# A change to a kernel

A Trainium2 kernel in Tile. Each change is traced through the code before it is run; then its result is given, and at the end why.

## The inputs

From the reference program:

~~~python
kernel_name = 'mk_metaformer_d4_conv_nhwc128_228c95'
~~~

The reference program's inputs, by name, type and shape:

~~~text
x: float32 [4, 64, 128, 128]
L0_conv_k_spec: float32 [1, 8, 16, 9, 2]
L0_conv_k_sw: float32 [1, 8]
L0_conv_k_sb: float32 [8]
L0_conv_q_spec: float32 [1, 8, 16, 9, 2]
L0_conv_q_sw: float32 [1, 8]
L0_conv_q_sb: float32 [8]
L0_conv_v_spec: float32 [1, 8, 16, 9, 2]
L0_conv_v_sw: float32 [1, 8]
L0_conv_v_sb: float32 [8]
L0_conv_p_spec: float32 [8, 1, 32, 17, 2]
L0_conv_p_sw: float32 [8, 1]
L0_conv_p_sb: float32 [1]
L0_conv_m1_spec: float32 [1, 1, 32, 17, 2]
L0_conv_m1_sw: float32 [1, 1]
L0_conv_m1_sb: float32 [1]
L0_conv_m2_spec: float32 [1, 1, 32, 17, 2]
L0_conv_m2_sw: float32 [1, 1]
L0_conv_m2_sb: float32 [1]
L0_conv_n1_g: float32 [1]
L0_conv_n1_b: float32 [1]
L0_conv_an_g: float32 [1]
L0_conv_an_b: float32 [1]
L0_conv_n2_g: float32 [1]
L0_conv_n2_b: float32 [1]
L0_conv_mo_g: float32 [1]
L0_conv_mo_b: float32 [1]
L0_ffn_W: float32 [128, 128]
L0_ffn_V: float32 [128, 128]
L0_ffn_gamma: float32 [128]
L0_ffn_beta: float32 [128]
L1_conv_enc_w: float32 [256, 128]
L1_conv_enc_b: float32 [256]
L1_conv_dec_w: float32 [128, 256]
L1_conv_dec_b: float32 [128]
L1_ffn_router_w: float32 [128, 8]
L1_ffn_router_b: float32 [8]
L1_ffn_expert_w: float32 [8, 128, 128]
L1_ffn_expert_b: float32 [8, 128]
L2_conv_ln_g: float32 [64]
L2_conv_ln_b: float32 [64]
L2_conv_in_proj_w: float32 [256, 64]
L2_conv_conv_w: float32 [128, 1, 4]
L2_conv_conv_b: float32 [128]
L2_conv_x_proj_w: float32 [36, 128]
L2_conv_dt_proj_w: float32 [128, 4]
L2_conv_dt_proj_b: float32 [128]
L2_conv_A_log: float32 [128, 16]
L2_conv_D: float32 [128]
L2_conv_out_proj_w: float32 [64, 128]
L2_conv_fc1_w: float32 [512, 128]
L2_conv_fc1_b: float32 [512]
L2_conv_fc2_w: float32 [128, 512]
L2_conv_fc2_b: float32 [128]
L2_ffn_W: float32 [128, 128]
L2_ffn_V: float32 [128, 128]
L2_ffn_gamma: float32 [128]
L2_ffn_beta: float32 [128]
L3_conv_gcn_weight: float32 [1024, 1024]
L3_conv_gcn_bias: float32 [1024]
L3_conv_gcn_q_w: float32 [256, 1024]
L3_conv_gcn_q_b: float32 [256]
L3_conv_gcn_k_w: float32 [256, 1024]
L3_conv_gcn_k_b: float32 [256]
L3_conv_gcn_v_w: float32 [1024, 1024]
L3_conv_gcn_v_b: float32 [1024]
L3_conv_q_w: float32 [256, 1024]
L3_conv_q_b: float32 [256]
L3_conv_k_w: float32 [256, 1024]
L3_conv_k_b: float32 [256]
L3_conv_v_w: float32 [1024, 1024]
L3_conv_v_b: float32 [1024]
L3_ffn_gate_w: float32 [64, 128]
L3_ffn_gate_b: float32 [64]
L3_ffn_weight1: float32 [64, 129, 512]
L3_ffn_weight2: float32 [64, 513, 128]
~~~

## The kernel

This version passes the check below. Parts that the changes do not touch are left out, as marked.

~~~python
import math
from contextlib import ExitStack
import numpy as np
import concourse.bass as bass
import concourse.tile as tile
from concourse import mybir
from concourse.masks import make_identity
F32 = mybir.dt.float32
I32 = mybir.dt.int32
U32 = mybir.dt.uint32
I16 = mybir.dt.int16
U8 = mybir.dt.uint8
BF16 = mybir.dt.bfloat16
AF = mybir.ActivationFunctionType
ALU = mybir.AluOpType
AX = mybir.AxisListType
PSUM = bass.MemoryType.PSUM
DRAM = bass.MemoryType.DRAM
P = 128
# ... lines 20 to 25 stand in the diff
        nc = self.nc
        pool = ctx.enter_context(tc.tile_pool(name="env", bufs=1))
        self.cells = pool
        self.scratch = ctx.enter_context(tc.tile_pool(name="scratch", bufs=4))
        self.ident = pool.tile([P, P], F32, name="ident")
        make_identity(nc, self.ident)
# ... lines 32 to 37 left out
def rsqrt(env, out, var, eps):
# ... lines 39 to 42 left out
    nc.scalar.activation(out, var, AF.Sqrt, bias=e)
    nc.vector.reciprocal(out, out)
    nc.vector.scalar_tensor_tensor(t, var, e, out, ALU.add, ALU.mult)
    nc.vector.scalar_tensor_tensor(t, t, -0.5, out, ALU.mult, ALU.mult)
    nc.vector.scalar_tensor_tensor(out, t, 1.5, out, ALU.add, ALU.mult)
def row_stats(env, pool, x, n, tag):
# ... lines 49 to 59 left out
    mean, sq = st[:, :, :, 1], st[:, :, :, 2]
    nc.vector.tensor_sub(d, mean[:, :, 0], mean[:, :, 1])
    nc.vector.tensor_add(mv[:, :, 0], mean[:, :, 0], mean[:, :, 1])
    nc.vector.tensor_add(mv[:, :, 1], sq[:, :, 0], sq[:, :, 1])
# ... lines 64 to 78 left out
def l0_constants():
    n = np.arange(128)
    kx = np.concatenate([np.arange(16), np.arange(-16, 0)])
    ky = np.arange(17)
    c = {}
    th = 2 * np.pi * np.outer(n, kx) / 128
    fx = np.concatenate([np.cos(th), -np.sin(th)], 1) / 128
    k64 = np.arange(-32, 32)
    e = np.einsum("hk,wk->wh", np.exp(2j * np.pi * np.outer(np.arange(64), k64) / 64),
                  np.exp(-2j * np.pi * np.outer(n, k64) / 128)) / 128
    c["fx"] = np.concatenate([fx, e.real, e.imag], 1)
    ph = 2 * np.pi * np.outer(n, ky) / 128
    co, si = np.cos(ph) / 128, np.sin(ph) / 128
    c["fy"] = np.stack([np.concatenate([co, -si], 1), np.concatenate([si, co], 1)], 1)
    f = np.zeros((128, 2, 2, KR))
    f[:, 0, 0, 0:17], f[:, 0, 0, 32:49] = co, -si
    f[:, 0, 1, 0:17], f[:, 0, 1, 32:49] = si, co
    f[:, 1, 0, 0:17], f[:, 1, 0, 32:49] = -si, -co
    f[:, 1, 1, 0:17], f[:, 1, 1, 32:49] = co, -si
    c["fk"] = f
    k33 = np.arange(33)
    s = np.where((k33 == 0) | (k33 == 32), 1.0, math.sqrt(2.0))
    p3 = 2 * np.pi * np.outer(n, k33) / 128
    co, si = np.cos(p3) * s, np.sin(p3) * s
# ... lines 103 to 118 stand in the diff
    gam[8, 0] = 2.0
    c["gam"] = 64.0 * gam.reshape(144)
    m = np.full((128, 128), -1e30)
    m[:64, :64] = 0
# ... lines 123 to 130 stand in the diff
    s = pool.tile([n, 16, 9, 2], F32, name=tag)
    nc.vector.tensor_copy(s.rearrange("p a b r -> p (a b r)"), w.rearrange("p a b r -> p (a b r)"))
    for r, op in ((0, ALU.add), (1, ALU.subtract)):
        t = pool.tile([n, 7], F32, name=tag + "_t%d" % r)
        nc.vector.tensor_tensor(t, w[:, 1:8, 0, r], w[:, 15:8:-1, 0, r], op)
        nc.vector.tensor_scalar(s[:, 1:8, 0, r], t, 0.5, None, ALU.mult)
# ... lines 137 to 140 left out
def l0_conv(env, x, out, tscr, prm, cst):
    nc, tc = env.nc, env.tc
    KCH = ((0, 11), (11, 22), (22, 32))
    with ExitStack() as ctx:
        cp = ctx.enter_context(tc.tile_pool(name="l0cst", bufs=1))
        dram = ctx.enter_context(tc.tile_pool(name="l0d", bufs=1, space=DRAM))
# ... lines 147 to 150 left out
        fx = const(cp, "fx", [P, 192])
# ... lines 152 to 160 left out
        modes = [dram.tile([KR, 64, P], F32, name="modes%d" % g) for g in range(2)]
        with ExitStack() as mctx:
            def pool(name, bufs, **kw):
                return mctx.enter_context(tc.tile_pool(name=name, bufs=bufs, **kw))
            mp, gp, ap, bp = pool("l0modes", 1), pool("l0g", 2), pool("l0a", 1), pool("l0b", 2)
            psum = pool("l0ps", 2, space=PSUM)
            pst = pool("l0pt", 1, space=PSUM)
            fy = const(mp, "fy", [P, 2, 34])
            fg = const(mp, "fg", [P, 2, 64])
            def forward(g):
# ... lines 171 to 175 left out
                for s0 in range(0, P, NB):
                    xt = bp.tile([P, NB, C], F32, name="xt")
                    nc.sync.dma_start(xt, x[i0 + s0 : i0 + s0 + NB].rearrange("t w c -> w t c"))
# ... lines 179 to 183 left out
                    nc.vector.tensor_mul(rv[:, s0 : s0 + NB], mv[:, :, 1], rs)
                    nc.vector.tensor_mul(rv[:, s0 : s0 + NB], rv[:, s0 : s0 + NB], rs)
                    tt = bp.tile([P, NB, C], F32, name="tt")
                    for j in range(NB):
                        if j % 8 in (0, 3, 6):
                            nc.scalar.activation(
                                tt[:, j, :], xt[:, j, :], AF.Identity, bias=nb[:, j : j + 1], scale=rs[:, j : j + 1]
# ... lines 191 to 195 left out
                    nc.gpsimd.dma_start(tscr[i0 + s0 : i0 + s0 + NB].rearrange("t w c -> w t c"), tt)
                    yb = bp.tile([P, NB, P], F32, name="yb")
                    for j in range(0, NB, 2):
                        p1 = psum.tile([P, 2, 192], F32, name="p1")
                        for k in range(2):
                            nc.tensor.matmul(p1[:, k, :], tt[:, j + k, :], fx, start=True, stop=True)
                        nc.scalar.copy(ylow[:, s0 + j : s0 + j + 2, :], p1[:, :, 0:64])
                        nc.scalar.copy(yb[:, j : j + 2, :], p1[:, :, 64:192])
                    p2 = psum.tile([P, NB, 32], F32, name="p2")
                    for k in range(2):
                        for r in range(2):
                            nc.tensor.matmul(
                                p2[64 * k : 64 * k + 64], fg[:, r, :],
                                yb[:, :, 64 * r + 32 * k : 64 * r + 32 * k + 32], start=(r == 0), stop=(r == 1),
                            )
                    nc.vector.tensor_copy(rr[:, :, s0 : s0 + NB], p2.rearrange("k t h -> k h t"))
                alpha = gp.tile([P, P], F32, name="alpha")
                pa = pst.tile([P, P], F32, name="pg")
                nc.tensor.matmul(pa, env.mean_w, rv, start=True, stop=True)
                rsqrt(env, alpha, pa, env.eps5)
                nc.vector.tensor_scalar(alpha, alpha, sc["n1_g"], None, ALU.mult)
                pa = pst.tile([P, P], F32, name="pg")
                nc.tensor.transpose(pa, alpha, env.ident)
                acol = gp.tile([P, 1], F32, name="acol")
                nc.vector.tensor_copy(acol, pa[:, 0:1])
                c32 = gp.tile([P, 32, 34], F32, name="c32")
                for k0, k1 in KCH:
# ... lines 223 to 226 left out
                    nc.scalar.activation(c32[:, k0:k1, :], p3[:, 0 : k1 - k0, :], AF.Copy, scale=acol)
# ... lines 228 to 237 left out
            first = forward(0)
# ... lines 239 to 249 left out
            with tc.tile_pool(name="l0w", bufs=1) as wp:
                col = {}
                for k in ("q_sw", "k_sw", "v_sw", "p_sw", "v_sb"):
                    col[k] = wp.tile([8, 1], F32, name="c_" + k)
                    a = prm[k]
                    a = a.rearrange("a b -> (a b)") if len(a.shape) == 2 else a
                    nc.sync.dma_start(col[k], a.unsqueeze(1))
                gam = wp.tile([8, 144], F32, name="gam")
                nc.sync.dma_start(gam, cst["l0c_gam"].partition_broadcast(8))
                sym = {}
                for k in "qkv":
                    w = wp.tile([8, 16, 9, 2], F32, name="w_" + k)
                    nc.sync.dma_start(w.rearrange("h a b r -> h (a b r)"),
                                      prm[k + "_spec"].rearrange("i o a b r -> (i o) (a b r)"))
                    sym[k] = symmetrize(nc, wp, w, "s_" + k)
                for k, d, dst in (("q", dqk[0], wqk[0]), ("k", dqk[1], wqk[1])):
                    t = wp.tile([8, 2, 144], F32, name="t_" + k)
                    one = wp.tile([1, 2, 144], F32, name="one_" + k)
                    s = sym[k].rearrange("h a b r -> h (a b) r")
                    nc.vector.tensor_scalar(t[:, 0, :], s[:, :, 0], col[k + "_sw"], None, ALU.add)
                    nc.vector.tensor_copy(t[:, 1, :], s[:, :, 1])
                    nc.vector.memset(one[:, 1, :], 0.0)
                    if k == "q":
                        nc.vector.tensor_mul(t, t, gam.unsqueeze(1).to_broadcast([8, 2, 144]))
                        nc.vector.tensor_copy(one[:, 0, :], gam[0:1])
                    else:
                        nc.vector.memset(one[:, 0, :], 1.0)
                    nc.sync.dma_start(d[0:8], t)
                    nc.sync.dma_start(d[8:9], one)
# ... lines 279 to 281 left out
                v2 = wp.tile([8, 2, 32, 17], F32, name="v2")
# ... lines 283 to 307 left out
                t0 = wp.tile([8, 1], F32, name="t0")
                nc.vector.tensor_add(t0, p[:, 0, 0:1], col["p_sw"])
                t0b = wp.tile([8, P], F32, name="t0b")
                nc.vector.tensor_scalar(t0, t0, col["v_sb"], None, ALU.mult)
                nc.vector.tensor_copy(t0b, t0.to_broadcast([8, P]))
                one8 = wp.tile([8, 1], F32, name="one8")
# ... lines 314 to 318 left out
            def attention(g, c32, ghigh, acol):
# ... lines 320 to 323 left out
                cr = c16[:, 0].rearrange("p a b -> p (a b)").unsqueeze(1).to_broadcast([P, 9, 144])
                ci = c16[:, 1].rearrange("p a b -> p (a b)").unsqueeze(1).to_broadcast([P, 9, 144])
# ... lines 326 to 338 left out
                for h in (8, 0, 1, 2, 3, 4, 5, 6, 7):
                    qk = []
                    for src in (qt, kt):
                        flat = src[:, h].rearrange("p r m -> p (r m)")
                        pt = psum.tile([96, 3, P], F32, name="p1")
# ... lines 344 to 346 left out
                        nc.scalar.copy(t, pt)
                        qk.append(t)
                    psc = psum.tile([P, P], F32, name="p2")
# ... lines 350 to 359 left out
                def head(h):
# ... lines 361 to 365 left out
                    m2 = bp.tile([P, 32, 17], F32, name="m2")
                    for o, a, b, op in ((f[:, :, 0:17], cre, cim, ALU.subtract), (f[:, :, 17:34], cim, cre, ALU.add)):
                        nc.vector.tensor_mul(o, a, em[:, 0])
                        nc.vector.tensor_mul(m2, b, em[:, 1])
                        nc.vector.tensor_tensor(o, o, m2, op)
                    return f
                nc.vector.tensor_add(att, att, mask.unsqueeze(1).to_broadcast([P, 8, P]))
                mx = ap.tile([P, 8], F32, name="mx")
                nc.vector.tensor_reduce(mx, att, AX.X, ALU.max)
                nc.vector.tensor_sub(att, att, mx.unsqueeze(2).to_broadcast([P, 8, P]))
# ... lines 376 to 378 left out
                nc.vector.tensor_mul(att, att, mx.unsqueeze(2).to_broadcast([P, 8, P]))
# ... lines 380 to 387 left out
                for h in range(8):
                    pt = psum.tile([P, P], F32, name="p1")
                    nc.tensor.transpose(pt, att[:, h, :], env.ident)
                    aT = bp.tile([P, P], F32, name="aT")
                    nc.scalar.copy(aT, pt)
# ... lines 393 to 395 left out
                om = ap.tile([P, 2, 32, KR], F32, name="om")
                nc.gpsimd.memset(om, 0.0)
                for (k0, k1), o in zip(KCH, po):
                    u = o[:, 0 : k1 - k0, :]
                    nc.vector.tensor_copy(om[:, 0, k0:k1, 0:17], u[:, :, 0:17])
                    nc.scalar.copy(om[:, 0, k0:k1, 32:49], u[:, :, 17:34])
# ... lines 402 to 407 left out
                for r in range(2):
                    for k0 in range(0, 32, 4):
                        pt = psum.tile([KR, 4, P], F32, name="p1")
                        for j in range(4):
                            nc.tensor.transpose(pt[:, j, :], om[:, r, k0 + j, :], env.ident)
                        lc = bp.tile([KR, 4, P], F32, name="lc")
                        (nc.scalar.copy if (k0 // 4) % 2 else nc.vector.tensor_copy)(lc, pt)
                        nc.gpsimd.dma_start(modes[g][:, 32 * r + k0 : 32 * r + k0 + 4, :], lc)
                pt = psum.tile([P, P], F32, name="p1")
                nc.tensor.transpose(pt, ah, env.ident)
                nc.vector.scalar_tensor_tensor(mix[g], pt, acol, env.ident, ALU.mult, ALU.add)
            attention(0, *first)
# ... lines 420 to 435 stand in the diff
                    nc.vector.tensor_scalar(w[q : q + 1, 1:16], t[q : q + 1], 0.5, None, ALU.mult)
                    nc.vector.tensor_scalar(
                        w[q : q + 1, 31:16:-1], t[q : q + 1], 0.5 if r == 0 else -0.5, None, ALU.mult
# ... lines 439 to 446 stand in the diff
            k[n] = cp.tile([P, 1], F32, name=n)
            if a:
                nc.vector.scalar_tensor_tensor(k[n], sc[a], sc[b], sc[c], ALU.mult, ALU.add)
                nc.vector.tensor_mul(k[n], k[n], k["first"])
            else:
                nc.vector.tensor_mul(k[n], sc[c], k["first"])
        k["s1"] = cp.tile([P, 1], F32, name="s1")
        nc.vector.tensor_mul(k["s1"], sc["m1_sw"], k["first"])
        k["c0"] = cp.tile([P, 1], F32, name="c0")
        nc.vector.tensor_add(k["c0"], sc["an_b"], sc["mo_b"])
        for g in range(2):
            i0 = g * P
            with tc.tile_pool(name="l0y", bufs=1) as yp:
                y = yp.tile([P, P, C], F32, name="y")
                with tc.tile_pool(name="l0t", bufs=1) as tp, tc.tile_pool(name="l0tp", bufs=3, space=PSUM) as psum:
# ... lines 462 to 464 left out
                    for c0 in range(0, C, 4):
                        pm = psum.tile([P, 4, P], F32, name="pm")
                        for j in range(4):
                            nc.tensor.matmul(pm[:, j, :], tk[:, :, c0 + j], mix[g], start=True, stop=True)
                        eng = nc.scalar.copy if (c0 // 4) % 2 else nc.vector.tensor_copy
                        eng(y[:, :, c0 : c0 + 4].rearrange("w t c -> w c t"), pm)
# ... lines 471 to 482 stand in the diff
            st = sm.tile([P, NB, 2, 3], F32, name=tag + "_st")
            for j in range(NB):
                nc.vector.bn_stats(st[:, j].rearrange("p s k -> p (s k)"), v[:, j, :])
            ps = ps1.tile([P, NB], F32, name="stat")
            for s in range(2):
                nc.tensor.matmul(ps, k["half_w"], st[:, :, s, 1], start=(s == 0), stop=(s == 1))
            mu = small(tag + "_mu")
            nc.scalar.copy(mu, ps)
            d = sm.tile([P, NB, 2], F32, name=tag + "_d")
            nc.vector.tensor_sub(d, st[:, :, :, 1], ps.unsqueeze(2).to_broadcast([P, NB, 2]))
            nc.vector.tensor_mul(d, d, d)
            nc.vector.scalar_tensor_tensor(d, st[:, :, :, 2], 1.0 / 64, d, ALU.mult, ALU.add)
            var = ps1.tile([P, NB], F32, name="stat")
            for s in range(2):
                nc.tensor.matmul(var, k["half_w"], d[:, :, s], start=(s == 0), stop=(s == 1))
# ... lines 498 to 560 stand in the diff
            rsqrt(env, ka, var, env.eps5)
            nc.vector.tensor_scalar(ka, ka, sc["an_g"], None, ALU.mult)
            nc.vector.tensor_mul(va, var, ka)
            nc.vector.tensor_mul(va, va, ka)
            rsqrt(env, kn, va, env.eps5)
# ... lines 566 to 578 stand in the diff
            def conv1(t0, pb):
                for j in range(4):
# ... lines 581 to 597 stand in the diff
            nc.vector.tensor_scalar(g2, g2, sc["mo_g"], None, ALU.mult)
            nc.vector.tensor_mul(mu2, mu2, g2)
            nc.vector.scalar_tensor_tensor(kb, kb, k["c0"], mu2, ALU.add, ALU.subtract)
            for j in range(NB):
                nc.vector.scalar_tensor_tensor(
                    xt[:, j, :], yt[:, j, :], ka[:, j : j + 1], xt[:, j, :], ALU.mult, ALU.add
                )
                nc.scalar.activation(
                    z2[:, j, :], z2[:, j, :], AF.Identity, bias=kb[:, j : j + 1], scale=g2[:, j : j + 1]
                )
            nc.vector.tensor_add(z2, z2, xt)
            nc.gpsimd.dma_start(out[i0 + s0 : i0 + s0 + NB].rearrange("t w c -> w t c"), z2)
RNN_L, RNN_K, RNN_TOL = 64, 16, 1e-6
def l1_constants():
    return {"l1c_rowend": np.asarray(ROW0[1:] + [1 << 20], np.float32),
            "l1c_diag": np.ascontiguousarray(np.diag(np.arange(1, W + 1)).reshape(W * W), np.int32)}
def rnn_ffn(env, x, out, w, vt, gamma, beta):
    nc, tc = env.nc, env.tc
    T = H * W
    L, NCH = RNN_L, T // RNN_L
    with tc.tile_pool(name="rc", bufs=1) as cp, tc.tile_pool(name="rw", bufs=3) as sb:
# ... lines 619 to 625 left out
        nc.sync.dma_start(gm, gamma.unsqueeze(1))
        nc.sync.dma_start(bt, beta.unsqueeze(1))
        wt = cp.tile([P, P], F32, name="wt")
        st = cp.tile([P, NI // 4, 6], F32, name="st")
        bias = cp.tile([P, 1], F32, name="bias")
# ... lines 631 to 633 left out
        def inputs(psum, stats):
            for i in range(0, NI, 4):
# ... lines 636 to 644 left out
                nc.scalar.copy(dst, pt.rearrange("c t w -> c (t w)"))
# ... lines 646 to 649 left out
        def step(zp, t, prev, put):
            for b in range(0, B, 2):
# ... lines 652 to 655 left out
                put(z, b)
        def sigmoid(dst, z):
            nc.scalar.activation(dst, z, AF.Sigmoid, bias=bias)
# ... lines 659 to 664 left out
        with tc.tile_pool(name="rp", bufs=2, space=PSUM) as psum:
            pw = psum.tile([P, P], F32, name="pw")
            nc.tensor.transpose(pw, w_sb, env.ident)
            nc.scalar.copy(wt, pw)
# ... lines 669 to 674 left out
            nc.vector.tensor_mul(bias, mv[:, 0:1], k)
            nc.vector.tensor_sub(bias, bt, bias)
# ... lines 677 to 679 left out
            nc.scalar.copy(wt, pw)
        bad = cp.tile([1, 1], I32, name="bad")
        with tc.tile_pool(name="rz", bufs=4, space=PSUM) as zp:
            state = None
            for t in range(L - RNN_K, L):
                new = sb.tile([P, B, NCH], F32, name="warm")
                def put(z, b):
                    if t < L - 1:
                        sigmoid(new[:, b : b + 2, :], z)
                    else:
                        sigmoid(start[:, b : b + 2, 1:NCH], z[:, :, 0 : NCH - 1])
                step(zp, t, None if state is None else lambda b: state[:, b : b + 2, :], put)
# ... lines 692 to 700 left out
            m1 = cp.tile([1, 1], F32, name="m1")
            nc.vector.tensor_reduce(m1, pm, AX.X, ALU.max)
            nc.vector.tensor_scalar(bad, m1, RNN_TOL * RNN_TOL, None, ALU.is_gt)
        flag = nc.values_load(bad[0:1, 0:1], min_val=0, max_val=1, skip_runtime_bounds_check_because="it is a comparison")
        with tc.If(flag > 0):
            with tc.For_i(0, NCH - 1, 1):
                with tc.tile_pool(name="rp", bufs=2, space=PSUM) as psum, tc.tile_pool(
                    name="rz", bufs=4, space=PSUM
# ... lines 709 to 714 left out
        with tc.tile_pool(name="rt", bufs=3, space=PSUM) as tp:
# ... lines 716 to 724 left out
def pair_chunks(t, half, flip):
# ... lines 726 to 728 left out
    lo = v[:, :, 0, :]
    out = []
    if half >= SORT_CH:
        for a in range(n // (2 * half)):
            for b in range(0, half, SORT_CH):
                out.append((lo[:, a : a + 1, b : b + SORT_CH], hi[:, a : a + 1, b : b + SORT_CH]))
    else:
        m = SORT_CH // half
        for a in range(0, n // (2 * half), m):
            out.append((lo[:, a : a + m, :], hi[:, a : a + m, :]))
# ... lines 739 to 748 left out
def l1_sort(env, dscr, pk):
    nc, tc = env.nc, env.tc
    n = W * W
    with tc.tile_pool(name="sk", bufs=1) as kp, tc.tile_pool(name="st", bufs=3) as sb:
        for g in range(2):
# ... lines 754 to 761 left out
            for half, flip in sort_network(n):
                for (a, b), (ia, ib) in zip(pair_chunks(key, half, flip), pair_chunks(idx, half, flip)):
# ... lines 764 to 770 left out
                    nc.scalar.copy(ti, ia)
                    lo = tmp(F32, "lo", a)
                    nc.vector.tensor_tensor(lo, a, b, ALU.min)
                    nc.vector.tensor_tensor(b, a, b, ALU.max)
                    nc.scalar.copy(a, lo)
# ... lines 776 to 787 left out
            for half, flip in sort_network(n):
                for a, b in pair_chunks(key, half, flip):
                    lo = tmp(F32, "lo", a)
                    nc.vector.tensor_tensor(lo, a, b, ALU.min)
                    nc.vector.tensor_tensor(b, a, b, ALU.max)
                    nc.scalar.copy(a, lo)
# ... lines 794 to 801 left out
SEG, TIES = 256, 64
# ... lines 803 to 825 left out
def l1_ranks(env, dscr, pk, masks, tables):
# ... lines 827 to 830 left out
    with ExitStack() as ctx:
        kp = ctx.enter_context(tc.tile_pool(name="sk", bufs=1))
        mp = ctx.enter_context(tc.tile_pool(name="sm", bufs=3))
        sb = ctx.enter_context(tc.tile_pool(name="sb", bufs=2))
        psum = ctx.enter_context(tc.tile_pool(name="sp", bufs=1, space=PSUM))
# ... lines 836 to 849 left out
        first = kp.tile([P, 2], F32, name="first")
        nc.vector.tensor_copy(first, image)
        one = kp.tile([P, TIES], F32, name="one")
        nc.vector.memset(one, 1.0)
# ... lines 854 to 869 left out
        def sort_stage(g, i, old, new):
            p, k = stages[i]
            lo, hi = merge_pairs(old, p, k)
            nlo, nhi = merge_pairs(new, p, k)
            m = mp.tile([P, NSORT // 2], U8, name="turned")
            nc.vector.tensor_tensor(shaped(m, i), lo, hi, ALU.is_gt)
            nc.scalar.dma_start(masks[g][:, starts[i] : starts[i] + counts[i]], m[:, 0 : counts[i]])
            nc.vector.tensor_tensor(nlo, lo, hi, ALU.min)
            nc.vector.tensor_tensor(nhi, lo, hi, ALU.max)
            if k < p:
                o = old.rearrange("q (a c) -> q a c", c=2 * p)
                w = new.rearrange("q (a c) -> q a c", c=2 * p)
                nc.scalar.copy(w[:, :, 0:k], o[:, :, 0:k])
                nc.scalar.copy(w[:, :, 2 * p - k : 2 * p], o[:, :, 2 * p - k : 2 * p])
        def back_stage(g, i):
# ... lines 885 to 887 left out
            lo, hi = merge_pairs(ranks[g], p, k)
            mv = shaped(m, i)
            for part in merge_halves(p, k):
                part = (slice(None),) + part
                l, h, t = lo[part], hi[part], mv[part]
# ... lines 893 to 895 left out
                nc.scalar.copy(kv, l)
# ... lines 897 to 907 left out
        def finish(g, ta, tb):
            r = ranks[g]
            rf = ta
            nc.scalar.copy(rf, r)
# ... lines 912 to 918 left out
            for s in range(2):
                nc.scalar.activation(pt[:, :, s], r, AF.Identity, bias=base[:, s : s + 1])
# ... lines 921 to 928 left out
            cp = sb.tile([P, NSORT // SEG, 8], I32, name="cp")
# ... lines 930 to 952 left out
            nc.vector.tensor_tensor(
                cmp, f.unsqueeze(2).to_broadcast([P, TIES, W]), rowend.unsqueeze(1).to_broadcast([P, TIES, W]),
# ... lines 955 to 968 left out
            nc.vector.tensor_scalar(where, pos[:, 0, :], first[:, 0:1], first[:, 1:2], ALU.add, ALU.subtract)
            nc.vector.tensor_mul(where, where, tied)
            nc.vector.tensor_scalar(where, where, first[:, 1:2], None, ALU.add)
            wi = kp.tile([P, TIES], I32, name="wi%d" % g)
            nc.vector.tensor_copy(wi, where)
            run = sb.tile([P, TIES], F32, name="run")
            nc.vector.tensor_scalar(more, more, -1.0, 1.0, ALU.mult, ALU.add)
            nc.vector.tensor_tensor_scan(run, one, more, 0.0, ALU.mult, ALU.add)
# ... lines 977 to 981 left out
            nc.vector.tensor_tensor(
                before, pf.unsqueeze(1).to_broadcast([P, n2, n2]), pf.unsqueeze(2).to_broadcast([P, n2, n2]), ALU.is_lt
# ... lines 984 to 988 left out
            nc.vector.tensor_add(rk, rk, twice.unsqueeze(1).to_broadcast([P, 2, TIES]))
# ... lines 990 to 995 left out
            for t in range(TIES):
                nc.gpsimd.indirect_dma_start(
                    out=pk[g], out_offset=bass.IndirectOffsetOnAxis(ap=wi[:, t : t + 1], axis=0),
# ... lines 999 to 1017 left out
        m1 = kp.tile([1, 1], F32, name="m1")
        nc.vector.tensor_reduce(m1, pm, AX.X, ALU.max)
        mi = env.cells.tile([1, 1], I32, name="mi")
        nc.vector.tensor_copy(mi, m1)
# ... lines 1022 to 1024 left out
def normed_transposed(env, sb, psum, x, n, eps, tag):
# ... lines 1026 to 1029 left out
    for i in range(0, n, 4):
# ... lines 1031 to 1033 left out
        nc.scalar.copy(yt[:, i : i + 4, :], pt)
    return y, yt
def l1_distances(env, x, dscr):
    nc, tc = env.nc, env.tc
    with tc.tile_pool(name="dc", bufs=1) as cp, tc.tile_pool(name="ds", bufs=3) as sb, tc.tile_pool(
        name="dp", bufs=2, space=PSUM
    ) as psum:
        ones = cp.tile([P, P], F32, name="ones")
        nc.vector.memset(ones, 1.0)
        dv = dscr.rearrange("t (n m) -> n t m", n=W)
        for i in range(0, NI, 4):
# ... lines 1045 to 1051 left out
            nc.vector.tensor_mul(dg, pg, env.ident.unsqueeze(1).to_broadcast([P, 4, P]))
# ... lines 1053 to 1055 left out
            nc.tensor.matmul(pr, ones, dg, start=True, stop=True)
# ... lines 1057 to 1061 left out
def l1_layer(env, x, out, dscr, pk, masks, cv, ff, tables):
# ... lines 1063 to 1065 left out
    NB, E = 8, 8
    with tc.tile_pool(name="ec", bufs=1) as cp, tc.tile_pool(name="es", bufs=2) as sb, tc.tile_pool(
        name="ep", bufs=1, space=PSUM
    ) as psum, tc.tile_pool(name="ep2", bufs=2, space=PSUM) as ps2:
# ... lines 1070 to 1083 left out
        nc.vector.tensor_copy(ebb, eb.unsqueeze(2).to_broadcast([P, 2, P]))
# ... lines 1085 to 1100 left out
        ones = cp.tile([P, 1], F32, name="ones")
        nc.vector.memset(ones, 1.0)
        pv16 = [t[0 : P * W * W, :].rearrange("(t n m) o -> n t (m o)", t=P, n=W) for t in pk]
        for i in range(0, NI, NB):
# ... lines 1105 to 1114 left out
            nc.vector.tensor_add(xt, xt, cst.unsqueeze(1).to_broadcast([P, NB, C]))
            for j0 in range(0, NB, 4):
# ... lines 1117 to 1121 left out
                nc.scalar.activation(wT, pt, AF.Ln, scale=1.0 / (W * W))
                pw = psum.tile([P, 4], F32, name="pl")
                for j in range(4):
                    nc.tensor.matmul(pw[:, j : j + 1], wT[:, j, :], ones, start=True, stop=True)
# ... lines 1126 to 1131 left out
                nc.scalar.copy(v, pv)
# ... lines 1133 to 1143 left out
            nc.vector.tensor_add(e, pl, rb.unsqueeze(1).to_broadcast([P, NB, E]))
            mx = sb.tile([P, NB], F32, name="mx")
            nc.vector.tensor_reduce(mx, e, AX.X, ALU.max)
            nc.vector.tensor_sub(e, e, mx.unsqueeze(2).to_broadcast([P, NB, E]))
            nc.scalar.activation(e, e, AF.Exp)
            sm = sb.tile([P, NB], F32, name="sm")
            nc.vector.tensor_reduce(sm, e, AX.X, ALU.add)
            nc.vector.reciprocal(sm, sm)
            nc.vector.tensor_mul(e, e, sm.unsqueeze(2).to_broadcast([P, NB, E]))
            ei = e.unsqueeze(3).to_broadcast([P, NB, E, E])
            ej = e.unsqueeze(2).to_broadcast([P, NB, E, E])
            gt = sb.tile([P, NB, E, E], F32, name="gt")
            eq = sb.tile([P, NB, E, E], F32, name="eq")
            nc.vector.tensor_tensor(gt, ej, ei, ALU.is_gt)
            nc.vector.tensor_tensor(eq, ej, ei, ALU.is_equal)
            nc.vector.tensor_mul(eq, eq, below.unsqueeze(1).to_broadcast([P, NB, E, E]))
            nc.vector.tensor_add(gt, gt, eq)
            rk = sb.tile([P, NB, E], F32, name="rk")
            nc.vector.tensor_reduce(rk, gt, AX.X, ALU.add)
            g = sb.tile([P, NB, E], F32, name="g")
            nc.vector.scalar_tensor_tensor(g, rk, 1.5, e, ALU.is_lt, ALU.mult)
            nc.vector.tensor_reduce(sm, g, AX.X, ALU.add)
            nc.vector.reciprocal(sm, sm)
            nc.vector.tensor_mul(g, g, sm.unsqueeze(2).to_broadcast([P, NB, E]))
            for j0 in range(0, NB, 4):
# ... lines 1169 to 1172 left out
                nc.scalar.copy(gT, pg)
                pb = psum.tile([P, 4, C], F32, name="pb")
                for j in range(4):
                    nc.tensor.matmul(pb[:, j, :], gT[:, j, :], eb8, start=True, stop=True)
                nc.vector.tensor_add(xt[:, j0 : j0 + 4, :], xt[:, j0 : j0 + 4, :], pb)
# ... lines 1178 to 1187 left out
def l2_conv(env, x, out, prm):
    nc, tc = env.nc, env.tc
    D, S, R, F = 128, 16, 4, 4
# ... lines 1191 to 1195 left out
    T = 2 * S
    with ExitStack() as ctx:
        cp = ctx.enter_context(tc.tile_pool(name="mc", bufs=1))
        sb = ctx.enter_context(tc.tile_pool(name="ms", bufs=2))
        pa = ctx.enter_context(tc.tile_pool(name="mp", bufs=2, space=PSUM))
        pB = ctx.enter_context(tc.tile_pool(name="mb", bufs=2, space=PSUM))
        dram = ctx.enter_context(tc.tile_pool(name="md", bufs=3, space=DRAM))
        p1 = ctx.enter_context(tc.tile_pool(name="m1", bufs=1, space=PSUM))
# ... lines 1204 to 1219 left out
        pb = pa.tile([P, 2], F32, name="pa")
# ... lines 1221 to 1231 left out
            pc = pa.tile([P, D], F32, name="pa")
# ... lines 1233 to 1256 left out
        b1 = load("b1", [P, F], prm["fc1_b"].rearrange("(k f) -> f k", k=F))
        f2 = load("f2", [P, F, C], prm["fc2_wT"].rearrange("(k f) c -> f k c", k=F))
        b2 = load("b2", [P, C], prm["fc2_b"].partition_broadcast(P))
# ... lines 1260 to 1272 left out
        def norm(n, t0):
# ... lines 1274 to 1284 left out
            def var():
# ... lines 1286 to 1290 left out
            def scale(js):
# ... lines 1292 to 1308 left out
                nc.scalar.activation(tile_of(x_, "sq", [P, L], bufs=1), x_["xn"][:, 3:], AF.Square)
# ... lines 1310 to 1316 left out
                nc.scalar.activation(tile_of(x_, "r2", [P, L], bufs=1), x_["rs"], AF.Square, scale=math.sqrt(0.5))
            def newton1():
                nc.gpsimd.tensor_tensor(x_["r2"], x_["r2"], x_["v"], ALU.mult)
# ... lines 1320 to 1343 left out
        def project(n, t0):
# ... lines 1345 to 1356 left out
                    tile_of(x_, "pc%d" % b, [P, L], "pa", pool=pa)
# ... lines 1358 to 1369 left out
                pz = tile_of(x_, "pz%d" % b, [P, L], "pa", pool=pa)
# ... lines 1371 to 1380 left out
                ps = tile_of(x_, "ps%d" % b, [3 * N + R, L], "pa", pool=pa)
# ... lines 1382 to 1400 left out
                pu = tile_of(x_, "pu%d" % b, [P, L], "pa", pool=pa)
# ... lines 1402 to 1422 left out
            def scaled(b):
                nc.gpsimd.tensor_tensor(
                    tile_of(x_, "dx%d" % b, [P, L]), x_["dt%d" % b], x_["xs%d" % b], ALU.mult
                )
# ... lines 1427 to 1452 left out
        def leave(n, t0):
# ... lines 1454 to 1466 left out
            def bias(b):
                res = x_["res%d" % b]
                nc.gpsimd.tensor_tensor(res, res, b2.unsqueeze(1).to_broadcast([P, NW // 2, C]), ALU.add)
# ... lines 1470 to 1494 left out
            def put(b):
                res = x_["res%d" % b]
                nc.vector.tensor_add(res, res, x_["p2%d" % b])
                ov = out[g * P + b * H : g * P + b * H + H].rearrange("h (q s) c -> s h q c", s=2)
                for s in range(2):
                    nc.sync.dma_start(ov[s, :, w0 // 2 : w0 // 2 + NW // 2, :], res[s * H : s * H + H])
# ... lines 1501 to 1547 left out
        def one_state(t):
            x_, b, s, first = unit(t)
# ... lines 1550 to 1565 left out
                tile_of(x_, "py%d" % b, [P, L], "py", 1, pool=p1)
# ... lines 1567 to 1599 left out
def l3_conv(env, x, out, prm):
    nc, tc = env.nc, env.tc
    PIX, G, KT, O = 1024, 32, 8, 2
    TOP = 2 * G // 3
    with ExitStack() as ctx:
        cp = ctx.enter_context(tc.tile_pool(name="gc", bufs=1))
        xl = [cp.tile([P, W, C], F32, name="xl%d" % g) for g in range(2)]
        gb = [cp.tile([P, P], F32, name="gb%d" % g) for g in range(2)]
        with ExitStack() as mctx:
            mp = mctx.enter_context(tc.tile_pool(name="gm", bufs=1))
# ... lines 1610 to 1623 left out
                    pt = psum.tile([P, 4, P], F32, name="pa")
# ... lines 1625 to 1639 left out
            def project(name, src, n):
                wt = weights(name + "_wT", 0)
                bias = column(name + "_b", O)
                dst = mp.tile([P, O, n], F32, name=name)
                for o in range(O):
                    ps = psum.tile([P, n], F32, name="pa")
# ... lines 1646 to 1654 left out
            pa = psum.tile([P, P], F32, name="pa")
# ... lines 1656 to 1668 left out
            gt = row.rearrange("p (i j) -> p i j", i=G)
# ... lines 1670 to 1689 left out
            pa = psum.tile([P, P], F32, name="pa")
# ... lines 1691 to 1693 left out
            bias = column("gcn_v_b", KT)
# ... lines 1695 to 1698 left out
                ps = psum.tile([P, P], F32, name="pa")
# ... lines 1700 to 1714 left out
            bias = column("gcn_bias", KT)
            posT = mp.tile([P, KT, P], F32, name="vT")
            for k in range(KT):
                ps = psum.tile([P, P], F32, name="pa")
# ... lines 1719 to 1728 left out
            for g in range(2):
                pa = psum.tile([P, P], F32, name="pa")
# ... lines 1731 to 1743 left out
                pa = psum.tile([P, P], F32, name="pa")
# ... lines 1745 to 1755 left out
                pa = psum.tile([P, P], F32, name="pa")
# ... lines 1757 to 1760 left out
        with tc.tile_pool(name="go", bufs=3) as sb, tc.tile_pool(name="gop", bufs=4, space=PSUM) as psum:
# ... lines 1762 to 1770 left out
def l3_ffn(env, x, out, prm):
    nc, tc = env.nc, env.tc
    E, K, T, KH = 64, 8, H * W, 4
    rows = x.rearrange("t w c -> (t w) c")
    with ExitStack() as ctx:
        cp = ctx.enter_context(tc.tile_pool(name="xc", bufs=1))
        sb = ctx.enter_context(tc.tile_pool(name="xs", bufs=2))
        prob = [cp.tile([P, T], F32, name="prob%d" % g) for g in range(2)]
        gw = cp.tile([P, E], F32, name="gw")
# ... lines 1780 to 1783 left out
        b1 = cp.tile([P, E, KH], F32, name="b1")
        b2 = cp.tile([P, C], F32, name="b2")
        for b in range(2):
            nc.sync.dma_start(b2[b * E : b * E + E], prm["weight2"][:, KH * P, :])
        with tc.tile_pool(name="xp", bufs=2, space=PSUM) as psum, tc.tile_pool(name="xq", bufs=1) as qp:
# ... lines 1789 to 1842 left out
        with tc.tile_pool(name="xw", bufs=3) as wp, tc.tile_pool(name="xwp", bufs=2, space=PSUM) as psum:
# ... lines 1844 to 1869 left out
        with tc.tile_pool(name="xo", bufs=3) as op, tc.tile_pool(name="xop", bufs=3, space=PSUM) as psum:
# ... lines 1871 to 1941 left out
~~~

## The check

Each version is built for the chip and then run in the instruction-level simulator with its race detector on. The run must end, and the outputs must be finite and agree with the reference within bounds. A version can fail by a data race, a semaphore race, a deadlock, NaN or inf, wrong values, a read of memory that it has not written, or a refusal by the build. The simulator fills memory that was never written with NaN and refuses most reads of bytes that still belong to an earlier tile. Tile gives a tile its slot at its first write; tiles of one tag take their slots in the order in which the code first writes them, while other ready work may be reordered; a deadlock over slots is found when the kernel is built.

## Change 1, to the kernel above

~~~diff
--- before.py
+++ after.py
@@ -20,6 +20,7 @@
 B, H, W, C = 4, 64, 128, 128
 NI = B * H
 KR = 49
+KH = 64 + KR
 class Env:
     def __init__(self, ctx, tc):
         self.tc, self.nc = tc, tc.nc
@@ -103,16 +104,18 @@
     c["fg"] = np.stack([np.concatenate([co, -si[:, 1:32]], 1),
                         np.concatenate([si, co[:, 1:32]], 1)], 1) / 128
     ex = 2 * np.pi * np.outer(kx, n) / 128
-    c["ex"] = np.concatenate([np.cos(ex), -np.sin(ex)], 0)
+    c["ex"] = np.concatenate([np.cos(ex), -np.sin(ex)] * 2, 0)
     ey = 2 * np.pi * np.outer(ky, n) / 128
     g = np.where(ky == 0, 1.0, 2.0)[:, None]
-    e = np.zeros((KR, 128))
+    e = np.zeros((KH, 128))
     e[0:17], e[32:49] = g * np.cos(ey), -g * np.sin(ey)
+    e[64:] = e[0:KR]
     c["ey"] = e
-    e = np.zeros((KR, 32))
+    e = np.zeros((KH, 32))
     e[0:17] = np.where(ky == 0, 1.0, 2.0)[:, None]
     e[0, 0], e[0, 16] = 0.0, 0.5
     e[32:49] = e[0:17]
+    e[64:] = e[0:KR]
     c["gw"] = e
     gam = np.full((16, 9), 2.0)
     gam[:, 0] = 1.0
@@ -123,8 +126,11 @@
     m[64:, 64:] = 0
     c["mask"] = m
     e = np.zeros((128, 1))
-    e[0] = 1.0
+    e[0] = e[64] = 1.0
     c["first"] = e
+    e = np.zeros((KH, 128))
+    e[0:KR, 0:64] = e[64:, 64:] = 1.0
+    c["sides"] = e
     return {"l0c_" + k: np.ascontiguousarray(v, np.float32) for k, v in c.items()}
 def symmetrize(nc, pool, w, tag):
     n = w.shape[0]
@@ -420,16 +426,17 @@
             attention(1, *forward(1))
         columns(("an_g", "an_b", "n2_g", "n2_b", "mo_g", "mo_b", "m1_sw", "m1_sb", "m2_sw", "m2_sb"))
         k = {n: const(cp, n, s) for n, s in (
-            ("ex", [64, W]), ("ey", [KR, C]), ("fk", [P, 2, 2, KR]), ("gw", [KR, 32]), ("first", [P, 1]))}
+            ("ex", [P, W]), ("ey", [KH, C]), ("fk", [P, 2, 2, KR]), ("gw", [KH, 32]), ("first", [P, 1]),
+            ("sides", [KH, P]))}
         for n in ("m1", "m2"):
             for r in range(2):
-                w = cp.tile([KR, 32], F32, name="%s_w%d" % (n, r))
+                w = cp.tile([KH, 32], F32, name="%s_w%d" % (n, r))
                 nc.vector.memset(w, 0.0)
                 src = prm[n + "_spec"][0, 0, :, :, r].rearrange("a b -> b a")
-                for q in (0, 32):
+                for q in (0, 32, 64, 96):
                     nc.sync.dma_start(w[q : q + 17, :], src)
-                t = cp.tile([KR, 15], F32, name="%s_t%d" % (n, r))
-                for q in (0, 32):
+                t = cp.tile([KH, 15], F32, name="%s_t%d" % (n, r))
+                for q in (0, 32, 64, 96):
                     nc.vector.tensor_tensor(
                         t[q : q + 1], w[q : q + 1, 1:16], w[q : q + 1, 31:16:-1], ALU.add if r == 0 else ALU.subtract
                     )
@@ -439,8 +446,6 @@
                     )
                     nc.vector.memset(w[q : q + 1, 0:1], 0.0)
                 k["%s_w%d" % (n, r)] = w
-        k["ones"] = cp.tile([KR, P], F32, name="onesk")
-        nc.vector.memset(k["ones"], 1.0)
         k["half_w"] = cp.tile([P, P], F32, name="half_w")
         nc.vector.memset(k["half_w"], 0.5 / P)
         for n, (a, b, c) in (("b1", ("m1_sw", "n2_b", "m1_sb")), ("b2", (None, None, "m2_sb"))):
@@ -471,12 +476,10 @@
                 l0_mixer(env, x, out, i0, y, modes[g], fx, k, sc)
 def l0_mixer(env, x, out, i0, y, modes, fx, k, sc):
     nc, tc = env.nc, env.tc
-    NB = 16
-    with tc.tile_pool(name="l0m", bufs=2) as sb, tc.tile_pool(name="l0m1", bufs=1) as sb1, tc.tile_pool(
-        name="l0s", bufs=2
-    ) as sm, tc.tile_pool(name="l0mp", bufs=2, space=PSUM) as psum, tc.tile_pool(
-        name="l0mq", bufs=1, space=PSUM
-    ) as ps1:
+    NB, HB = 16, 8
+    with tc.tile_pool(name="l0m", bufs=2) as sb, tc.tile_pool(name="l0s", bufs=2) as sm, tc.tile_pool(
+        name="l0mp", bufs=2, space=PSUM
+    ) as psum, tc.tile_pool(name="l0mq", bufs=1, space=PSUM) as ps1:
         def small(name):
             return sm.tile([P, NB], F32, name=name)
         def image_stats(v, tag):
@@ -498,63 +501,83 @@
             return mu, var
         def spectral(src, n):
             yl = sb.tile([P, NB, 64], F32, name="yl")
-            for j in range(0, NB, 8):
-                p1 = ps1.tile([P, 8, 64], F32, name="p1")
-                for q in range(8):
-                    nc.tensor.matmul(p1[:, q, :], src[:, j + q, :], fx[:, 0:64], start=True, stop=True)
-                nc.scalar.copy(yl[:, j : j + 8, :], p1)
-            t = ps1.tile([KR, 2, NB, 32], F32, name="p2")
+            for j in range(0, NB, 4):
+                p1 = psum.tile([P, 4, P], F32, name="p1")
+                for q in range(4):
+                    nc.tensor.matmul(p1[:, q, :], src[:, j + q, :], fx[:, 0:P], start=True, stop=True)
+                nc.scalar.copy(yl[:, j : j + 4, :], p1[:, :, 0:64])
+            t = ps1.tile([KH, 2, HB, 32], F32, name="p2")
             for s in range(2):
-                for r in range(2):
-                    nc.tensor.matmul(
-                        t[:, s], k["fk"][:, s, r, :], yl[:, :, 32 * r : 32 * r + 32], start=(r == 0), stop=(r == 1)
-                    )
-            wr = k[n + "_w0"].unsqueeze(1).to_broadcast([KR, 2 * NB, 32])
-            wi = k[n + "_w1"].unsqueeze(1).to_broadcast([KR, NB, 32])
-            m1 = sb1.tile([KR, 2, NB, 32], F32, name="m1")
-            m2 = sb1.tile([KR, 2, NB, 32], F32, name="m2")
+                for q, j in ((0, 0), (64, HB)):
+                    for r in range(2):
+                        nc.tensor.matmul(
+                            t[q : q + KR, s], k["fk"][:, s, r, :], yl[:, j : j + HB, 32 * r : 32 * r + 32],
+                            start=(r == 0), stop=(r == 1),
+                        )
+            wr = k[n + "_w0"].unsqueeze(1).to_broadcast([KH, 2 * HB, 32])
+            wi = k[n + "_w1"].unsqueeze(1).to_broadcast([KH, HB, 32])
+            m1 = sb.tile([KH, 2, HB, 32], F32, name="m1")
+            m2 = sb.tile([KH, 2, HB, 32], F32, name="m2")
             nc.vector.tensor_mul(m1.rearrange("p s t k -> p (s t) k"), t.rearrange("p s t k -> p (s t) k"), wr)
             nc.vector.tensor_mul(m2[:, 0], t[:, 1], wi)
             nc.vector.tensor_mul(m2[:, 1], t[:, 0], wi)
-            o = sb.tile([KR, NB, 64], F32, name="o")
+            o = sb.tile([KH, HB, 64], F32, name="o")
             nc.vector.tensor_sub(o[:, :, 0:32], m1[:, 0], m2[:, 0])
-            sq = sb1.tile([KR, NB, 32], F32, name="sq")
+            sq = sb.tile([KH, HB, 32], F32, name="sq")
             nc.scalar.activation(sq, o[:, :, 0:32], AF.Square)
             nc.vector.tensor_add(o[:, :, 32:64], m1[:, 1], m2[:, 1])
-            nc.vector.tensor_mul(sq, sq, k["gw"].unsqueeze(1).to_broadcast([KR, NB, 32]))
-            red = sm.tile([KR, NB], F32, name="red")
+            nc.vector.tensor_mul(sq, sq, k["gw"].unsqueeze(1).to_broadcast([KH, HB, 32]))
+            red = sm.tile([KH, HB], F32, name="red")
             nc.vector.tensor_reduce(red, sq, AX.X, ALU.add)
-            var = ps1.tile([P, NB], F32, name="stat")
-            nc.tensor.matmul(var, k["ones"], red, start=True, stop=True)
+            var = ps1.tile([P, HB], F32, name="stat")
+            nc.tensor.matmul(var, k["sides"], red, start=True, stop=True)
             return o, var
         def inverse(modes_of, put, use):
-            for t0 in range(0, NB, 4):
-                pa = psum.tile([64, 4, C], F32, name="pa")
+            for t0 in range(0, HB, 4):
+                pa = [ps1.tile([P, 4, C], F32, name="pa%d" % h) for h in range(2)]
                 for j in range(4):
-                    nc.tensor.matmul(pa[:, j, :], modes_of(t0 + j), k["ey"], start=True, stop=True)
-                gt = sb.tile([64, 4, C], F32, name="gt")
-                put(t0, gt, pa)
-                pb = psum.tile([P, 4, C], F32, name="pb")
-                nc.tensor.matmul(pb, k["ex"], gt, start=True, stop=True)
-                use(t0, pb)
+                    for h in range(2):
+                        q = 64 * h
+                        nc.tensor.matmul(
+                            pa[h][q : q + 64, j, :], modes_of(q, t0 + j), k["ey"][q : q + KR], start=True, stop=True
+                        )
+                gt = sb.tile([P, 4, C], F32, name="gt")
+                for h in range(2):
+                    put(64 * h, t0, gt, pa[h])
+                pb = [ps1.tile([P, 4, C], F32, name="pb%d" % h) for h in range(2)]
+                for h in range(2):
+                    q = 64 * h
+                    nc.tensor.matmul(pb[h], k["ex"][q : q + 64], gt[q : q + 64], start=True, stop=True)
+                for h in range(2):
+                    use(h * HB + t0, pb[h])
         def scaled(scale, bias):
-            def put(t0, gt, pa):
+            def put(q, t0, gt, pa):
                 for j in range(4):
                     nc.scalar.activation(
-                        gt[:, j, :], pa[:, j, :], AF.Identity, bias=bias(t0 + j), scale=scale[0:64, t0 + j : t0 + j + 1]
+                        gt[q : q + 64, j, :], pa[q : q + 64, j, :], AF.Identity, bias=bias(q, t0 + j),
+                        scale=scale[q : q + 64, t0 + j : t0 + j + 1],
                     )
             return put
+        def halves(v, name):
+            w = sm.tile([P, HB], F32, name=name)
+            for h in range(2):
+                nc.vector.tensor_copy(w[64 * h : 64 * h + 64], v[64 * h : 64 * h + 64, HB * h : HB * h + HB])
+            return w
         for s0 in range(0, P, NB):
             xt = sb.tile([P, NB, C], F32, name="xt")
             nc.sync.dma_start(xt, x[i0 + s0 : i0 + s0 + NB].rearrange("t w c -> w t c"))
-            lo = sb.tile([KR, 64, NB], F32, name="lo")
-            nc.sync.dma_start(lo, modes[:, :, s0 : s0 + NB])
+            lo = sb.tile([KH, 64, HB], F32, name="lo")
+            for h in range(2):
+                nc.sync.dma_start(lo[64 * h : 64 * h + KR], modes[:, :, s0 + HB * h : s0 + HB * h + HB])
             yt = y[:, s0 : s0 + NB, :]
             def add_low(t0, pb):
                 nc.vector.tensor_add(yt[:, t0 : t0 + 4, :], yt[:, t0 : t0 + 4, :], pb)
-            inverse(lambda t: lo[:, :, t], lambda t0, gt, pa: nc.scalar.copy(gt, pa), add_low)
+            inverse(
+                lambda q, t: lo[q : q + KR, :, t],
+                lambda q, t0, gt, pa: nc.scalar.copy(gt[q : q + 64], pa[q : q + 64]), add_low,
+            )
             o, v1 = spectral(yt, "m1")
-            v1s = small("v1s")
+            v1s = sm.tile([P, HB], F32, name="v1s")
             nc.scalar.copy(v1s, v1)
             mu, var = image_stats(yt, "y")
             ka, kb, kn, kc, va = small("ka"), small("kb"), small("kn"), small("kc"), small("va")
@@ -566,13 +589,14 @@
             nc.vector.scalar_tensor_tensor(kn, kn, sc["n2_g"], ka, ALU.mult, ALU.mult)
             nc.vector.scalar_tensor_tensor(kc, mu, -1.0, kn, ALU.mult, ALU.mult)
             nc.vector.scalar_tensor_tensor(kb, mu, -1.0, ka, ALU.mult, ALU.mult)
-            nc.vector.tensor_mul(v1s, v1s, kn)
-            nc.vector.tensor_mul(v1s, v1s, kn)
-            r1 = small("r1")
+            knh = halves(kn, "knh")
+            nc.vector.tensor_mul(v1s, v1s, knh)
+            nc.vector.tensor_mul(v1s, v1s, knh)
+            r1 = sm.tile([P, HB], F32, name="r1")
             rsqrt(env, r1, v1s, env.eps5)
-            nc.vector.tensor_mul(r1, r1, kn)
-            b1 = small("b1")
-            nc.vector.tensor_scalar(b1, kc, k["s1"], k["b1"], ALU.mult, ALU.add)
+            nc.vector.tensor_mul(r1, r1, knh)
+            b1 = halves(kc, "b1")
+            nc.vector.tensor_scalar(b1, b1, k["s1"], k["b1"], ALU.mult, ALU.add)
             ks = small("ks")
             nc.vector.tensor_scalar(ks, kn, sc["m1_sw"], None, ALU.mult)
             z = sb.tile([P, NB, C], F32, name="zz")
@@ -581,17 +605,17 @@
                     nc.vector.scalar_tensor_tensor(
                         z[:, t0 + j, :], yt[:, t0 + j, :], ks[:, t0 + j : t0 + j + 1], pb[:, j, :], ALU.mult, ALU.add
                     )
-            inverse(lambda t: o[:, t, :], scaled(r1, lambda t: b1[0:64, t : t + 1]), conv1)
+            inverse(lambda q, t: o[q : q + KR, t, :], scaled(r1, lambda q, t: b1[q : q + 64, t : t + 1]), conv1)
             nc.scalar.activation(z, z, AF.Gelu)
             o2, v2 = spectral(z, "m2")
-            r2 = small("r2")
+            r2 = sm.tile([P, HB], F32, name="r2")
             rsqrt(env, r2, v2, env.eps5)
             z2 = sb.tile([P, NB, C], F32, name="z2")
             def conv2(t0, pb):
                 nc.vector.scalar_tensor_tensor(
                     z2[:, t0 : t0 + 4, :], z[:, t0 : t0 + 4, :], sc["m2_sw"], pb, ALU.mult, ALU.add
                 )
-            inverse(lambda t: o2[:, t, :], scaled(r2, lambda t: k["b2"][0:64]), conv2)
+            inverse(lambda q, t: o2[q : q + KR, t, :], scaled(r2, lambda q, t: k["b2"][q : q + 64]), conv2)
             mu2, var2 = image_stats(z2, "z")
             g2 = small("g2")
             rsqrt(env, g2, var2, env.eps5)
~~~

### Trace

1. The diff, hunk by hunk.
 - `KH = 64 + KR` = 113, a module name. `l3_ffn` binds its own `KH` of 4.
 - Constants: `ex` goes to 128 rows, `ey` and `gw` to 113, `first` gains row 64, and `sides` [113,128] is new.
 - `k`: new shapes, filters `w` and `t` of 113 rows written at q = 0, 32, 64, 96. `onesk` is removed.
 - Pools: `l0m1` goes; `m1`, `m2`, `sq` move to `l0m` with two buffers.
 - `spectral`: `p1` moves to `l0mp`; `p2` is [113,2,8,32] filled at partitions 0 and 64; `red` and `stat` get 8 columns; `sides` is the reducing operand.
 - `inverse`, `scaled`: tags `pa0`, `pa1`, `pb0`, `pb1` in `l0mq`, two partition halves.
 - `halves`, the `lo` load, `v1s`, `r1`, `b1`, `r2`: 8 columns, halves on partitions 0-63 and 64-127.

2. Constants. `ex` holds 32 cosine and 32 sine rows, doubled to 128. `e[64:] = e[0:KR]` is 49 rows into 49 rows for a 113-row array. `e[0:17] = ... [:, None]` broadcasts to 32 columns as before. `first` has ones at 0 and 64, the zero-frequency row of each half. The shapes agree with `("ex", [P, W])`, `("ey", [KH, C])`, `("gw", [KH, 32])` and `("sides", [KH, P])`. The body of `const` is left out, but the `"l0c_" + k` naming covers `sides`.

3. Filters. The last DMA is `w[96:113]`, 17 rows, ending exactly at 113. The preceding `nc.vector.memset(w, 0.0)` writes all 113 rows, so rows 49 to 63 of `w` are zero. `t[q : q + 1]` is written before it is read, at each of the four starts. No row outside those is read from `t`.

4. PSUM space. `l0mp`: `p1` is [P,4,128], 2048 bytes, one bank, two buffers: 2 banks. `l0mq`: `stat` 1, `p2` 2·8·32·4 = 2048 bytes so 1, `pa0`, `pa1`, `pb0`, `pb1` 4. The sum is 2 + 1 + 1 + 4 = 8 banks, all there are. `l0tp` is opened by the `with` around the `pm` loop, and the call stands outside that block by its indentation. SBUF shrinks: `m1`, `m2` keep 4 KiB each in total, `o` and `lo` each halve, and `sq` stays at 2 KiB in total.

5. The first `inverse`, t0 = 0, j = 0. `lo[0:49, :, 0]` and `lo[64:113, :, 0]` are stationary, `ey[q:q+49]` moving. Does any of this touch unwritten rows of `lo`? The two DMAs write `lo[0:49]` and `lo[64:113]`, and `lambda q, t: lo[q : q + KR, :, t]` reads just those. Outputs go to `pa[0][0:64]` and `pa[1][64:128]`. The operands start in different row groups, and the Trainium skill, PSUM page, says row tiles must not write one bank at once. `pa0` and `pa1` are different tags, so different banks; likewise `pb0`, `pb1`.

6. The rest of `inverse`. `put` fills `gt[0:64]` from `pa0` and `gt[64:128]` from `pa1`, so all 128 partitions of `gt` are written before `gt[q : q + 64]` is read. `use(h * HB + t0, pb[h])` covers images 0-3, 8-11, then 4-7, 12-15. All 16 are served. With one buffer, the t0 = 4 writes of `pa0` come after the t0 = 0 reads, earlier in code order, so no slot cycle appears.

7. `spectral`, matmuls. `p1`: j = 0, 4, 8, 12, four 128-column outputs in 512 words; columns 0:64 are copied to `yl`. For `t`: s = 0, q = 0, j = 0 writes `t[0:49, 0]`; q = 64, j = 8 writes `t[64:113, 0]`; s = 1 does the same into columns 256-511. Does the s = 1 start flag harm s = 0? It clears the bits of the bank in those quadrants, but the s = 0 groups have already had both matmuls, so the data stands.

8. Which partitions of `t` are written at all? `fk` gives exactly KR = 49 output columns, so q = 0 ends at partition 48 and q = 64 begins at 64. Partitions 49 to 63 get nothing. Rows 17 to 31 are different: `f = np.zeros((128, 2, 2, KR))` makes the matmul write zeros there. The PSUM page says that on the inactive partitions of a written quadrant the written bit is set while the data is untouched, so no value arrives in 49-63 that way either.

9. Does anything read 49-63? `nc.vector.tensor_mul(m1.rearrange(...), t.rearrange("p s t k -> p (s t) k"), wr)` spans all 113 partitions, as `wr` is broadcast to `[KH, 2 * HB, 32]`. The same holds for `m2[:, 0]` from `t[:, 1]` and `m2[:, 1]` from `t[:, 0]`. No memset of `t` is printed inside `spectral`, whose lines are all shown. So 15 partitions are read without any write through this tile.

10. Could the zero filter hide it? `w` is zero there, but zero times NaN is NaN. It would flow to `o`, `sq` and `red`, and `sides`, zero in rows 49-63, contracts over all 113 partitions, so zero times NaN would spoil every `var`. The masking is only good for finite leftovers. Which leftover is there? The bank was used earlier in the layer by 128-partition tiles such as those of `l0ps` and `l0tp`, so the bytes probably hold an earlier tile's data, a read the check refuses; a word never written would hold NaN.

11. Remaining places. `halves` copies 8 columns per half into all 128 partitions, both written before use. `scale[q : q + 64, ...]` and `bias(q, t0 + j)` lie on the same partitions as `gt`. `conv1` still uses the full `ks`, image-indexed by `t0 + j`. `v1s`, `r1`, `r2` are all [P, 8] from a full-partition `stat`. None of these adds a fault.

12. Weighing. One fault is certain on every schedule: the first `spectral(yt, "m1")` at g = 0, s0 = 0 reads `t` partitions 49-63, which no matmul wrote. It comes before any output of the mixer. The forecast is a refused read of unwritten or earlier-tile bytes in PSUM at the `m1` multiply; the less likely form is NaN met later in `var`.

Verdict before the run: it reads memory that it has not written, or goes out of bounds (chance of passing: 4 in 100).

### Result

The version read memory that it had not written, or went out of bounds.

~~~text
RuntimeError: Attempt to read data for psum tensor p2_4085 (id: 328) accessed memory that's potentially conflicting with
  - po0_3367 (line 392, 
~~~

## Trying a fix

Steps 8 to 10 found it: `p2_4085` is the tile `t`, whose partitions 49 to 63 no matmul writes, and `po0_3367` is the earlier tile whose bytes the multiply into `m1` then reads. The message is cut after "line 392". Padding `fk` supplies zeros there.

~~~diff
--- before.py
+++ after.py
@@ -92,5 +92,5 @@
     co, si = np.cos(ph) / 128, np.sin(ph) / 128
     c["fy"] = np.stack([np.concatenate([co, -si], 1), np.concatenate([si, co], 1)], 1)
-    f = np.zeros((128, 2, 2, KR))
+    f = np.zeros((128, 2, 2, 64))
     f[:, 0, 0, 0:17], f[:, 0, 0, 32:49] = co, -si
     f[:, 0, 1, 0:17], f[:, 0, 1, 32:49] = si, co
@@ -427,5 +427,5 @@
         columns(("an_g", "an_b", "n2_g", "n2_b", "mo_g", "mo_b", "m1_sw", "m1_sb", "m2_sw", "m2_sb"))
         k = {n: const(cp, n, s) for n, s in (
-            ("ex", [P, W]), ("ey", [KH, C]), ("fk", [P, 2, 2, KR]), ("gw", [KH, 32]), ("first", [P, 1]),
+            ("ex", [P, W]), ("ey", [KH, C]), ("fk", [P, 2, 2, 64]), ("gw", [KH, 32]), ("first", [P, 1]),
             ("sides", [KH, P]))}
         for n in ("m1", "m2"):
@@ -509,8 +509,8 @@
             t = ps1.tile([KH, 2, HB, 32], F32, name="p2")
             for s in range(2):
-                for q, j in ((0, 0), (64, HB)):
+                for q, j, m in ((0, 0, 64), (64, HB, KR)):
                     for r in range(2):
                         nc.tensor.matmul(
-                            t[q : q + KR, s], k["fk"][:, s, r, :], yl[:, j : j + HB, 32 * r : 32 * r + 32],
+                            t[q : q + m, s], k["fk"][:, s, r, 0:m], yl[:, j : j + HB, 32 * r : 32 * r + 32],
                             start=(r == 0), stop=(r == 1),
                         )
~~~

The first half now writes partitions 0 to 63 and the second 64 to 112, so all 113 rows of `t` are covered, with zeros in 49 to 63. `fk` grows from 784 to 1024 bytes per partition, and PSUM stays at 8 banks. The remaining risk is a left-out use of the old width, or a second fault behind the refused read. Both look unlikely. Chance of passing: 86 in 100.

The patched version was refused by the build.

~~~text
ValueError: Not enough space for pool "l0w" with 16.96875 kb per partition, max_allocated=0 in MemoryType.SB. There was 16.90625 kb per partition left
  Pool allocated at kernel.py:256
  line 1963, in kernel: metaformer(tc, {k: aps[k] for k in laid}, out, {k: aps[k] for k in consts})
  line 1916, in metaformer: with ExitStack() as ctx:
~~~

### A second try, on top of the first

The run does not test the first cause: the build stopped earlier, because the first patch fell short on SBUF space. Pool `l0w` needs 16.96875 kb and 16.90625 kb is left, so 0.0625 kb or 64 bytes are missing. The padded `fk` is a tile of `cp`, which stays open around `l0w`. It went from 4·49·4 = 784 to 4·64·4 = 1024 bytes; in 32-byte units that is 224 bytes more, so 17.125 kb was left before. A repair has to give back at least 64 bytes. The four `t` tiles of the filter loop, 15 words or 64 bytes each after padding, have separate names in `cp` but are dead after their own iteration. One name lets them share a single slot and returns 192 bytes, while every matmul-written zero stays.

~~~diff
--- before.py
+++ after.py
@@ -436,5 +436,5 @@
                 for q in (0, 32, 64, 96):
                     nc.sync.dma_start(w[q : q + 17, :], src)
-                t = cp.tile([KH, 15], F32, name="%s_t%d" % (n, r))
+                t = cp.tile([KH, 15], F32, name="mode_t")
                 for q in (0, 32, 64, 96):
                     nc.vector.tensor_tensor(
~~~

With 192 bytes back, 17.09375 kb is left for a pool of 16.96875 kb. Against the first failing version `cp` grows by only 32 bytes, and the mixer pools had shrunk by about 8 KiB. Each `t` is read before the next one is first written, so the single slot gives no cycle. The gap rows of `p2` are still written with zeros; a second hidden fault is the main risk. Chance of passing: 87 in 100.

The patched version passed the check.

The run confirms that the padded `fk`, the 64-row first half and the shared name `mode_t` together pass the check; the patched version was not run on a chip, and no run tested a hunk alone. This cures the fault: every row of `t` that is read is written. It gives up separate slots for the four filter `t` tiles, so each one waits for the last use of the one before. A zero fill of `t[32:64]` before the matmuls is another place to mend, untested here.

## Why change 1 failed

The check refuses most reads of bytes that still belong to an earlier tile, this one among them, whatever the value is multiplied by. Before the change `t` had exactly the partitions that `fk` filled, which protected the same multiplies.

The second fault came from the first patch: a pool opened inside another can take only the space that the open pools leave, so a constant widened in `cp` counts against `l0w` although `l0w` never uses it.

On a chip (not run) the leftovers would be multiplied by rows 49-63 of `w`, which are zero, and `sides` and `gw` are zero there too; `inverse` reads only `q : q + KR`. Finite leftovers cannot reach the output, so likely only the checker objects.

The trace in hindsight. Steps 8 and 9 decided it, and they hold.

Step 10's "such as those of `l0ps` and `l0tp`" was a guess about the earlier occupant; the message names `po0`, whose tile line is left out. The printed part of the message gives neither the partitions nor the reading instruction; both come from the code. The result settles step 10's doubt for leftover data, at least in part of the bytes read. Step 2 rested on the left-out body of `const`.

Step 4 weighed the SBUF of the mixer alone. The tight place was `l0w`, which the first forecast did not weigh when it counted the growth of `fk`. The pass of the patched version showed no further fault behind the refused read.

To carry over. When blocks placed at different start partitions of one tile leave rows between them, check who writes the gap rows before an instruction spans the whole tile; a zero filter on those rows does not make the read legal for this check. When a repair widens a constant, count its bytes against each pool that is opened while the constant's pool is open.
